# # Attention with adjacency bias, then normalized graph layers

A Trainium2 kernel in raw Bass, and a series of changes to it. Each change is traced through the code, then its result is given.

For each head the kernel scores 1354 queries against 1354 keys, adds twice the adjacency matrix, takes a softmax and sums the values, then runs normalized graph layers. The tensor engine scores pairs of blocks 17 passes ahead so that the vector engine can reduce them to row maxima. Each of three batches per group is closed by `batch_max`, transposed by `turn_max`, split into three bf16 parts by `split_max` and copied by SP into rows 96 to 98 of `q_sb`. The 33 steps of a group then score, exponentiate and weight the values through a six-slot ring, with the bias added or multiplied as `KIND` says. Cumulative semaphore counts, scaled by the loop trip `it`, order the engines and the copies.

## The inputs

The reference program's inputs, by name, type and shape:

~~~text
x: float32 [1354, 128]
adj: float32 [1354, 1354]
L0_gnn_Wq: float32 [1024, 128]
L0_gnn_Wk: float32 [1024, 128]
L0_gnn_Wv: float32 [1024, 128]
L0_gnn_Wo: float32 [128, 1024]
L1_gnn_W: float32 [128, 128]
L1_gnn_b: float32 [128]
L2_gnn_kernel: float32 [128, 128]
L2_gnn_bias: float32 [128]
L3_gnn_v_node_feats: float32 [4096, 128]
L3_gnn_uv_W1: float32 [128, 128]
L3_gnn_uv_b1: float32 [128]
L3_gnn_uv_W2: float32 [128, 128]
L3_gnn_uv_b2: float32 [128]
L3_gnn_uv_W3: float32 [128, 128]
L3_gnn_uv_b3: float32 [128]
L3_gnn_vu_W1: float32 [128, 128]
L3_gnn_vu_b1: float32 [128]
L3_gnn_vu_W2: float32 [128, 128]
L3_gnn_vu_b2: float32 [128]
L3_gnn_vu_W3: float32 [128, 128]
L3_gnn_vu_b3: float32 [128]
~~~

## The kernel

This version passes the check below. Parts that the changes do not touch are left out, as marked.

~~~python
from contextlib import ExitStack
import concourse.bass as bass
from concourse import mybir
F32 = mybir.dt.float32
BF16 = mybir.dt.bfloat16
ALU = mybir.AluOpType
ACT = mybir.ActivationFunctionType
AX = mybir.AxisListType
N = 1354
D = 128
H = 8
P = 128
T = -(-N // P)
NPAD = T * P
KROWS = -(-N // T)
NKEYS = [KROWS if t < N - T * (KROWS - 1) else KROWS - 1 for t in range(T)]
RP = [min(P, N - P * i) for i in range(T)]
G = N * D
SCALE = float(D) ** -0.5
EPS = 1e-5
HG = 4
NG = D // HG
CW = [452, 452, 450]
C0 = [0, 452, 904]
MW = 452
M0 = [0, 451, 902]
NC = len(CW)
STEPS = NC * T
PAIRS = HG * T * NC // 2
BATCHES = [(0, 4), (4, 4), (8, T - 8)]
SLOTS = PAIRS + len(BATCHES)
PARTS = 3
SROWS = PARTS * PARTS * H
ZROWS = 96
MAXROWS = ZROWS + PARTS
ALLROWS = MAXROWS + PARTS
V1 = H + 1
RING = 6
LAG = 4
ACT_LEAD = RING
DVE_LEAD = RING
AHEAD = 17
ADD, MUL, PE = "a", "m", "p"
KIND = "mammamammammammamammammammamammam"
assert len(KIND) == STEPS
A_PAIRS, P_PAIRS = 0, 4
STEP_PAIRS = {ADD: A_PAIRS, PE: P_PAIRS}
_fixed = sum(STEP_PAIRS.get(x, 0) for x in KIND)
_rest = PAIRS - _fixed
_muls = KIND.count(MUL)
PAIRS_IN = []
for _s, _k in enumerate(KIND):
    _m = KIND[:_s].count(MUL)
    PAIRS_IN.append(STEP_PAIRS[_k] if _k != MUL else (_m + 1) * _rest // _muls - _m * _rest // _muls)
PASS_PAIRS = [PAIRS_IN[(w - AHEAD) % STEPS] for w in range(STEPS)]
PAIR_FROM = [sum(PASS_PAIRS[:w]) for w in range(STEPS + 1)]
BATCH_END = [next(w for w in range(STEPS) if 2 * PAIR_FROM[w] >= (i + n) * HG * NC) for i, n in BATCHES[:-1]] + [STEPS]
ADDS = KIND.count(ADD)
EXPS = STEPS - ADDS
MULS = KIND.count(MUL)
PLANS = {ADD: ["0123V", "01P23V", "0P12P3V"], MUL: ["0123V", "01P23V", "0P12P3V", "0P1P2P3V", "0P1P2P3PV"],
         PE: ["0123V", "01P23V", "0P12P3V", "0P1P2P3V", "0P1P2P3PV"]}
def slot_of(z):
    g, w = divmod(z, STEPS)
    return 0 if z == 0 else SLOTS * g + PAIR_FROM[w] + sum(w > e for e in [0] + BATCH_END[:-1]) - 1
def batch_before(z):
    g, w = divmod(z, STEPS)
    if z and w == 0:
        return len(BATCHES) * g - 1
    return len(BATCHES) * g + BATCH_END.index(w) if w in BATCH_END else None
def plan(u, maxing):
    p = 9
    items = []
    for x in PLANS[kind(u)][PAIRS_IN[u % STEPS]]:
        if x != "P":
            items.append(x)
        elif maxing:
            p += 1
            items.append(p)
    return items
def adds_before(u):
    return u // STEPS * ADDS + KIND[: u % STEPS].count(ADD)
def muls_before(u):
    return u // STEPS * MULS + KIND[: u % STEPS].count(MUL)
def exps_before(u):
    return u // STEPS * (STEPS - ADDS) + (u % STEPS - KIND[: u % STEPS].count(ADD))
def slot(u):
    return u % (2 * STEPS) % RING
def last_user(u):
    return next(v for v in range(u - 1, u - 2 * RING - 1, -1) if slot(v) == slot(u))
def kind(u):
    return KIND[u % STEPS]
UV, VU = (2, 3, 4), (5, 6, 7)
PROPS = [("x", (0,), "silu"), ("out", (0,), "silu"), ("x", (1,), "relu"),
         ("x", UV, "leaky"), ("out", VU, "leaky"), ("out", UV, "leaky"), ("out", VU, "leaky"), ("out", UV, "leaky")]
NORM_AFTER = {1: 1, 2: 2, 7: 3}
def wave(layers):
    return [(st, c - st) for c in range(NC + layers) for st in range(layers + 1) if 0 <= c - st < NC]
def build(nc, x, adj, wqkv, wo, weights, biases, out):
    ctx = ExitStack()
    with ctx:
        def sem(name):
            return ctx.enter_context(nc.semaphore(name))
        def sb(name, shape, dt):
            return ctx.enter_context(nc.sbuf_tensor(name, shape, dt))
        qk_parts = nc.dram_tensor("qk_parts", [2, PARTS, H, G], BF16, kind="Internal").ap()
        v_rows = nc.dram_tensor("v_rows", [G * V1], F32, kind="Internal").ap()
        x_cols = nc.dram_tensor("x_cols", [D, N], F32, kind="Internal").ap()
        att = nc.dram_tensor("att", [V1, G], F32, kind="Internal").ap()
        adjT = sb("adjT", [P, T, N], F32)
        ident = sb("ident", [P, P], F32)
        ident2 = sb("ident2", [P, P], F32)
        v_sb = sb("v_sb", [P, 2, HG, T * V1], F32)
        o_sb = sb("o_sb", [P, 2, 452], F32)
        maxes = sb("maxes", [P, 2 * PAIRS], F32)
        negmax = sb("negmax", [P, P], F32)
        rowrem = sb("rowrem", [16, P], F32)
        rowparts = sb("rowparts", [16, len(BATCHES), PARTS, P], BF16)
        biasrow = sb("biasrow", [PARTS, NPAD], BF16)
        ones3 = sb("ones3", [PARTS, KROWS], BF16)
        epst = sb("epst", [P, 1], F32)
        avg = sb("avg", [P, P], F32)
        EBSZ = MULS * 452
        QSZ, KSZ = 2 * HG * NPAD // 2, 2 * HG * N // 2
        RSZ = RING * HG * 452
        arena = sb("arena", [P, EBSZ + QSZ + KSZ + RSZ], F32)
        EB0, Q0, K0, R0 = 0, EBSZ, EBSZ + QSZ, EBSZ + QSZ + KSZ
        def carve(at, shape, rows=P, dt=F32):
            size = 1
            for n in shape:
                size *= n
            words = size if dt == F32 else size // 2
            v = arena[0:rows, at:at + words]
            if dt != F32:
                v = v.bitcast(dt)
            if len(shape) == 1:
                return v
            names = "abcd"[: len(shape)]
            return v.rearrange(f"p ({' '.join(names)}) -> p {' '.join(names)}",
                               **{k: n for k, n in zip(names, shape)})
        ebias = carve(EB0, [MULS, 452])
        q_sb = carve(Q0, [2, HG, NPAD], P, BF16)
        k_sb = carve(K0, [2, HG, N], P, BF16)
        ring = carve(R0, [RING, HG, 452])
# ... lines 145 to 148 left out
        w_nat = carve(R0, [3, H, D])
        parts = [carve(R0 + 3072 + 1536 * i, [PARTS, 1024], P, BF16) for i in range(2)]
        v_out = [carve(R0 + 6144, [P, V1]), carve(EB0 + T * D + 5120, [P, V1])]
        xT0 = carve(R0 + 6144 + P * V1, [NPAD])
        adj_nat = [carve(R0 + NPAD * i, [NPAD]) for i in range(2)]
        assert 6144 + P * V1 + NPAD <= RSZ and T * D + 5120 + P * V1 <= EBSZ and 2 * NPAD <= 3072
        at = 0
        oT = carve(0, [H, N]); at += H * N
# ... lines 157 to 171 left out
        ps = ctx.enter_context(nc.psum_tensor("ps", [P, 8, 512], F32))
        ST_BANK, PV_BANK = 4, 7
        s_ident = sem("s_ident")
        w_loaded = [sem(f"w_loaded{i}") for i in range(3)]
        x_loaded = sem("x_loaded")
        small_loaded = sem("small_loaded")
        fill = sem("fill")
        wt_ready = sem("wt_ready")
        wt_read = sem("wt_read")
        proj_ready = sem("proj_ready")
        proj_read = sem("proj_read")
        rem1_ready = sem("rem1_ready")
        part2_ready = sem("part2_ready")
        part3_ready = sem("part3_ready")
        parts_stored = [sem(f"parts_stored{i}") for i in range(2)]
        v_stored = [sem(f"v_stored{i}") for i in range(2)]
        adj_loaded = [sem(f"adj_loaded{i}") for i in range(2)]
        adjt_ready = sem("adjt_ready")
        adjt_read = sem("adjt_read")
        bmax_ready = sem("bmax_ready")
        brow_ready = sem("brow_ready")
        brow_step = sem("brow_step")
        brow_copied = sem("brow_copied")
        bb_ready = sem("bb_ready")
        eb_sum = sem("eb_sum")
        eb_ready = sem("eb_ready")
        pv_clear = sem("pv_clear")
        qk_loaded = [sem(f"qk_loaded{i}") for i in range(2)]
        v_loaded = [sem(f"v_loaded{i}") for i in range(2)]
        maxrow_loaded = [sem(f"maxrow_loaded{i}") for i in range(len(BATCHES))]
        s_ready = sem("s_ready")
        s_read = sem("s_read")
        negmax_ready = sem("negmax_ready")
        split_step = sem("split_step")
        st_ready = sem("st_ready")
        exps_done = sem("exps_done")
        adds_done = sem("adds_done")
        sbexp_done = sem("sbexp_done")
        mults_done = sem("mults_done")
        pv_done = sem("pv_done")
        o_copied = sem("o_copied")
        o_stored = [sem(f"o_stored{i}") for i in range(2)]
        xt_stored = sem("xt_stored")
        xt_loaded = sem("xt_loaded")
        wo_loaded = sem("wo_loaded")
        wot_ready = sem("wot_ready")
        wot_read = sem("wot_read")
        on_loaded = [sem(f"on_loaded{i}") for i in range(3)]
        rsum_ready = sem("rsum_ready")
        on_ready = sem("on_ready")
        ot_ready = sem("ot_ready")
        ot_read = sem("ot_read")
        y_ready = sem("y_ready")
        z_ready = sem("z_ready")
        mean_ready = sem("mean_ready")
        cen_ready = sem("cen_ready")
        sq_ready = sem("sq_ready")
        var_ready = sem("var_ready")
        std_ready = sem("std_ready")
# ... lines 231 to 241 left out
        N_ADJ = 3
        TB = [(0, 4), (4, 4), (8, T - 8)]
        @block.sync
        def _(sp):
# ... lines 246 to 250 left out
            def load_adj(i):
                if i == 0:
                    sp.wait_ge(wt_ready, 9)
                    sp.wait_ge(wt_read, 9)
                    sp.dma_start(x_cols, xT0[:, 0:N]).then_inc(xt_stored, 16)
                if i >= 2:
                    sp.wait_ge(adjt_ready, N_ADJ * (i - 1))
                    sp.wait_ge(bmax_ready, i - 1)
                sp.dma_start(adj_nat[i % 2][0:RP[i], 0:N], adj[P * i:P * i + RP[i], :]).then_inc(adj_loaded[i % 2], 16)
            for i in range(2):
                load_adj(i)
            for i in range(T):
                r = RP[i]
                for w in range(2):
                    e = 2 * i + w
                    sp.wait_ge(part3_ready, e + 1)
                    for k in range(PARTS):
                        sp.dma_start(qk_parts[w, k, :, P * P * i:P * P * i + r * P].rearrange("h (r j) -> r h j", j=P),
                                     parts[e % 2][0:r, k, :].rearrange("p (h j) -> p h j", h=H)).then_inc(parts_stored[e % 2], 16)
                sp.wait_ge(proj_read, 3 * i + 3)
                sp.dma_start(v_rows[P * P * V1 * i:P * V1 * (P * i + r)].rearrange("(r j) -> r j", j=P * V1),
                             v_out[i % 2][0:r, :, :].rearrange("p j h -> p (j h)")).then_inc(v_stored[i % 2], 16)
            for i in range(2):
                sp.wait_ge(parts_stored[i], 48 * T)
                sp.wait_ge(v_stored[i], 16 * len(range(i, T, 2)))
            def load_qk(g, par):
                for b in range(PARTS):
                    sp.dma_start(q_sb[24 * b:24 * b + 24, par, :, 0:N],
                                 qk_parts[0].rearrange("k h g -> (k h) g")[:, bass.ds(g * (HG * N), HG * N)]
                                 .rearrange("r (a n) -> r a n", a=HG)).then_inc(qk_loaded[par], 16)
                    for a in range(PARTS):
                        sp.dma_start(k_sb[24 * b + 8 * a:24 * b + 8 * a + 8, par, :, :].rearrange("r a n -> r (a n)"),
                                     qk_parts[1, b, :, bass.ds(g * (HG * N), HG * N)]).then_inc(qk_loaded[par], 16)
            def load_v(g, par):
                src = v_rows[bass.ds(g * (HG * N * V1), HG * N * V1)].rearrange("(a m) -> a m", a=HG)
                full = (KROWS - 1) * T * V1
                sp.dma_start(v_sb[0:KROWS - 1, par, :, :],
                             src[:, 0:full].rearrange("a (p x) -> p a x", x=T * V1)).then_inc(v_loaded[par], 16)
                sp.dma_start(v_sb[KROWS - 1:KROWS, par, :, 0:V1], src[:, full:full + V1].rearrange("(o a) x -> o a x", o=1)).then_inc(v_loaded[par], 16)
            def maxrows(it, beta):
                gbase, b = divmod(beta, len(BATCHES))
                i0, n = BATCHES[b]
                sp.wait_ge(split_step, it * (6 * len(BATCHES)) + (3 * beta + 3))
                for k in range(PARTS):
                    for a in range(HG):
                        row = q_sb[ZROWS + k:ZROWS + k + 1, gbase % 2, a, P * i0:P * (i0 + n)]
                        sp.dma_start(row.rearrange("o (i j) -> o i j", j=P),
                                     rowparts[a * n:(a + 1) * n, b, k, :]).then_inc(maxrow_loaded[b], 16)
            def store(g, q, c, cnt):
                sp.wait_ge(o_copied, cnt + 1)
                for a in range(HG):
                    sp.dma_start(att[:, bass.ds(g * (HG * N) + (a * N + C0[c]), CW[c])],
                                 o_sb[32 * a:32 * a + V1, q % 2, 0:CW[c]]).then_inc(o_stored[q % 2], 16)
            sp.wait_ge(fill, 4)
            load_qk(0, 0)
            load_qk(1, 1)
            load_v(0, 0)
            load_v(1, 1)
            for i in range(2, T):
                load_adj(i)
            sp.wait_ge(brow_step, 4)
            for k in range(PARTS):
                sp.dma_start(biasrow[k:k + 1, :].rearrange("o (i j) -> o i j", j=P), rowparts[0:T, 0, k, :]).then_inc(brow_copied, 16)
                for par in range(2):
                    for a in range(HG):
                        sp.dma_start(q_sb[MAXROWS + k:MAXROWS + k + 1, par, a, :].rearrange("o (i j) -> o i j", j=P),
                                     rowparts[0:T, 0, k, :]).then_inc(brow_copied, 16)
            maxrows(0, 0)
            def group(it, par, more_qk, more_max):
                g = it * 2 + par
                for c in range(NC - 1):
                    maxrows(it, 3 * par + c + 1)
                    store(g, NC * par + c, c, it * (2 * NC) + (NC * par + c + 1))
                if more_max:
                    maxrows(it, 3 * par + 3)
                if more_qk:
# ... lines 327 to 347 left out
            for n in range(8):
                sp.dma_start(wts[:, n, :], weights[n]).then_inc(small_loaded, 16)
                sp.dma_start(bia[:, n:n + 1], biases[n].rearrange("(d o) -> d o", o=1)).then_inc(small_loaded, 16)
            sp.wait_ge(nat_read, NC * (len(PROPS) + 1))
            full = (KROWS - 1) * T
            sp.dma_start(out[0:full, :].rearrange("(p t) d -> p t d", t=T), nat[0:KROWS - 1, :, :]).then_inc(out_stored, 16)
# ... lines 354 to 356 left out
        def _(pool):
# ... lines 358 to 366 left out
            def mults(it, u):
                c, t = divmod(u % STEPS, T)
                pool.wait_ge(exps_done, it * (2 * HG * EXPS) + HG * (exps_before(u) + 1))
                w = ring[0:NKEYS[t], slot(u), :, 0:CW[c]]
                e = ebias[0:NKEYS[t], muls_before(u % STEPS), 0:CW[c]].unsqueeze(1).to_broadcast([NKEYS[t], HG, CW[c]])
                nc.gpsimd.tensor_tensor(w, w, e, ALU.mult).then_inc(mults_done, 1)
            with pool.Fori(0, NG // 2) as it:
                for u in range(2 * STEPS):
                    if kind(u) == MUL:
                        mults(it, u)
        @block.scalar
        def _(act):
# ... lines 379 to 408 left out
            for i in range(T):
                for b, (t0, nt) in enumerate(TB):
                    n = N_ADJ * i + b
                    act.wait_ge(adjt_ready, n + 1)
# ... lines 413 to 415 left out
            for m in range(MULS):
                act.wait_ge(eb_sum, m + 1)
                s = [s for s in range(STEPS) if kind(s) == MUL][m]
                e = ebias[0:NKEYS[s % T], m, 0:CW[s // T]]
                nc.scalar.activation(e, e, ACT.Exp).then_inc(eb_ready, 1)
            def exps(it, u):
                c, t = divmod(u % STEPS, T)
                if kind(u) == ADD:
                    return
                if last_user(u) >= 0 or not isinstance(it, int) or it > 0:
                    act.wait_ge(pv_done, it * (2 * STEPS) + (last_user(u) + 1))
                for a in range(HG):
                    j = HG * u + a
                    act.wait_ge(st_ready, it * (2 * HG * STEPS) + (j + 1))
                    nc.scalar.activation(ring[0:NKEYS[t], slot(u), a, 0:CW[c]], ps[0:NKEYS[t], ST_BANK + j % 3, 0:CW[c]],
                                         ACT.Exp).then_inc(exps_done, 1)
            def sbexps(it, u):
                if kind(u) != ADD:
                    return
                c, t = divmod(u % STEPS, T)
                act.wait_ge(adds_done, it * (2 * HG * ADDS) + HG * (adds_before(u) + 1))
                w = ring[0:NKEYS[t], slot(u), :, 0:CW[c]]
                nc.scalar.activation(w, w, ACT.Exp).then_inc(sbexp_done, 1)
            def copy_sums(it, q):
                act.wait_ge(pv_done, it * (2 * STEPS) + T * (q + 1))
                act.wait_ge(o_stored[q % 2], it * (64 * NC) + (64 * (q // 2) + 16))
                nc.scalar.activation(o_sb[0:96 + V1, q % 2, 0:CW[q % NC]], ps[0:96 + V1, PV_BANK, 0:CW[q % NC]],
                                     ACT.Copy).then_inc(o_copied, 1)
# ... lines 444 to 447 left out
            def body(it, last):
                for xx in range(2 * STEPS):
                    u = xx + ACT_LEAD
                    if xx % T == T - 1:
                        copy_sums(it, xx // T)
                    if u < 2 * STEPS or not last:
                        exps(it, u)
                    if u - 1 < 2 * STEPS or not last:
                        sbexps(it, u - 1)
# ... lines 457 to 470 left out
            def norm(k):
                def std(c):
                    act.wait_ge(var_ready, NC * k + c + 1)
                    nc.scalar.activation(sq[:, C0[c]:C0[c] + CW[c]], ps[:, 7, 0:CW[c]], ACT.Sqrt, bias=epst[:]).then_inc(std_ready, 1)
                for c in range(NC):
                    act.wait_ge(cen_ready, NC * k + c + 1)
                    cs = slice(C0[c], C0[c] + CW[c])
                    nc.scalar.activation(sq[:, cs], cen[:, cs], ACT.Square).then_inc(sq_ready, 1)
                    if c:
                        std(c - 1)
                std(NC - 1)
            def naturals(k, rows):
                for b, (t0, nt) in enumerate(TB):
                    n = NC * k + b
                    act.wait_ge(nat_ready, n + 1)
                    nc.scalar.activation(nat[0:KROWS, t0:t0 + nt, :],
                                         ps[0:KROWS, 5 + b, 0:nt * D].rearrange("p (t d) -> p t d", d=D),
                                         ACT.Copy).then_inc(nat_read, 1)
            norm(0)
            dense = 0
            for k, (src, layers, fn) in enumerate(PROPS):
                naturals(k, None)
                for st, c in wave(len(layers)):
                    cs = slice(C0[c], C0[c] + CW[c])
                    if st == 0:
# ... lines 496 to 506 left out
                if k in NORM_AFTER:
                    norm(NORM_AFTER[k])
            naturals(len(PROPS), None)
        @block.vector
        def _(dve):
            def third(e):
                r = RP[e // 2]
                dve.wait_ge(part2_ready, e + 1)
                nc.vector.tensor_tensor(parts[e % 2][0:r, 2, :], rem[e % 2][0:r, :], parts[e % 2][0:r, 1, :],
                                        ALU.subtract).then_inc(part3_ready, 1)
# ... lines 517 to 520 left out
            nc.vector.memset(ones3[:], 1.0).then_inc(fill, 1)
            nc.vector.memset(q_sb[0:64, :, :, N:NPAD], 0.0)
            nc.vector.memset(q_sb[64:96, :, :, :], 0.0).then_inc(fill, 1)
            nc.vector.memset(k_sb[64:96, :, :, :], 0.0)
            nc.vector.memset(k_sb[96:128, :, :, :], 1.0).then_inc(fill, 1)
            nc.vector.memset(v_sb[:], 0.0).then_inc(fill, 1)
            for i in range(2):
                nc.vector.memset(o_sb[:, i, :], 0.0).then_inc(o_stored[i], 16)
            for b in range(len(BATCHES)):
                nc.vector.memset(rowparts[:, b, :, :], 0.0).then_inc(maxrow_loaded[b], 16)
            dve.wait_ge(wt_ready, 9)
            for i in range(2):
# ... lines 533 to 550 left out
            dve.wait_ge(brow_ready, 1)
            nc.vector.tensor_scalar(rowparts[0:T, 0, 0, :], ps[0:T, 6, 0:P], 2.0, None, ALU.mult).then_inc(brow_step, 1)
            dve.wait_ge(brow_step, 1)
            nc.vector.scalar_tensor_tensor(out=rowrem[0:T, :], in0=ps[0:T, 6, 0:P], scalar=2.0, in1=rowparts[0:T, 0, 0, :],
                                           op0=ALU.mult, op1=ALU.subtract).then_inc(brow_step, 1)
            dve.wait_ge(brow_step, 2)
            nc.vector.tensor_copy(rowparts[0:T, 0, 1, :], rowrem[0:T, :]).then_inc(brow_step, 1)
            dve.wait_ge(brow_step, 3)
            nc.vector.tensor_tensor(rowparts[0:T, 0, 2, :], rowrem[0:T, :], rowparts[0:T, 0, 1, :], ALU.subtract).then_inc(brow_step, 1)
            dve.wait_ge(v_stored[1], 16 * len(range(1, T, 2)))
            dve.wait_ge(adjt_read, N_ADJ * T)
            for m, s in enumerate(s for s in range(STEPS) if kind(s) == MUL):
                c, t = divmod(s, T)
                dve.wait_ge(bb_ready, c + 1)
                nc.vector.scalar_tensor_tensor(out=ebias[0:NKEYS[t], m, 0:CW[c]], in0=adjT[0:NKEYS[t], t, C0[c]:C0[c] + CW[c]],
                                               scalar=2.0, in1=ps[0:NKEYS[t], c, 0:CW[c]], op0=ALU.mult,
                                               op1=ALU.add).then_inc(eb_sum, 1)
            nc.vector.memset(ps[:, PV_BANK, :], 0.0).then_inc(o_copied, 1)
            def max_pair(it, z, p):
                sl = slot_of(z) + p
                col = 2 * (PAIR_FROM[z % STEPS] + p)
                dve.wait_ge(s_ready, it * (2 * SLOTS) + (sl + 1))
                nc.vector.tensor_reduce(maxes[:, col:col + 2], ps[:, 2 * (sl % 2):2 * (sl % 2) + 2, 0:MW], op=ALU.max,
                                        axis=AX.X).then_inc(s_read, 1)
            def batch_max(it, z):
                beta = batch_before(z + 1)
                if beta is None:
                    return
                i0, n = BATCHES[beta % 3]
                dve.wait_ge(s_read, it * (2 * SLOTS) + (slot_of(z) + PASS_PAIRS[z % STEPS]))
                nc.vector.tensor_reduce(negmax[:, 0:HG * n].rearrange("p (a i) -> p i a", i=n),
                                        maxes[:, HG * NC * i0:HG * NC * (i0 + n)].rearrange("p (i a c) -> p i a c", a=HG, c=NC),
                                        op=ALU.max, axis=AX.X, negate=True).then_inc(negmax_ready, 1)
            def split_max(it, z, sl):
                beta = batch_before(z)
                gbase, b = divmod(beta, len(BATCHES))
                n = HG * BATCHES[b][1]
                src = ps[0:n, 2 * (sl % 2), 0:P]
                dve.wait_ge(s_ready, it * (2 * SLOTS) + (sl + 1))
                if isinstance(it, int) and it == 0 and beta == 0:
                    dve.wait_ge(brow_copied, 16 * PARTS * (1 + 2 * HG))
                dve.wait_ge(maxrow_loaded[b], it * 384 + (192 * gbase + 16))
                nc.vector.tensor_copy(rowparts[0:n, b, 0, :], src).then_inc(split_step, 1)
                dve.wait_ge(split_step, it * (6 * len(BATCHES)) + (3 * beta + 1))
                nc.vector.tensor_tensor(rowrem[0:n, :], src, rowparts[0:n, b, 0, :], ALU.subtract).then_inc(s_read, 1)
                dve.wait_ge(s_read, it * (2 * SLOTS) + (sl + 1))
                nc.vector.tensor_copy(rowparts[0:n, b, 1, :], rowrem[0:n, :]).then_inc(split_step, 1)
                dve.wait_ge(split_step, it * (6 * len(BATCHES)) + (3 * beta + 2))
                nc.vector.tensor_tensor(rowparts[0:n, b, 2, :], rowrem[0:n, :], rowparts[0:n, b, 1, :],
                                        ALU.subtract).then_inc(split_step, 1)
            def add_bias(it, u, a):
                c, t = divmod(u % STEPS, T)
                if a == 0 and (last_user(u) >= 0 or not isinstance(it, int) or it > 0):
                    dve.wait_ge(pv_done, it * (2 * STEPS) + (last_user(u) + 1))
                j = HG * u + a
                dve.wait_ge(st_ready, it * (2 * HG * STEPS) + (j + 1))
                nc.vector.scalar_tensor_tensor(
                    out=ring[0:NKEYS[t], slot(u), a, 0:CW[c]], in0=adjT[0:NKEYS[t], t, C0[c]:C0[c] + CW[c]],
                    scalar=2.0, in1=ps[0:NKEYS[t], ST_BANK + j % 3, 0:CW[c]], op0=ALU.mult,
                    op1=ALU.add).then_inc(adds_done, 1)
            def step(it, u, maxing, scoring=True):
                z = u + AHEAD
                for x in plan(u, maxing) if scoring else [p + 10 for p in range(PASS_PAIRS[z % STEPS])]:
                    if not isinstance(x, str):
                        max_pair(it, z, x - 10)
                    elif x != "V" and kind(u) == ADD:
                        add_bias(it, u, int(x))
                if maxing:
                    batch_max(it, z)
                if batch_before(z) is not None and (maxing or z == 2 * STEPS):
                    split_max(it, z, slot_of(z) + (PASS_PAIRS[z % STEPS] if maxing else 0))
            for u in range(-AHEAD, 0):
# ... lines 623 to 641 left out
                def close(c):
                    cs = slice(C0[c], C0[c] + CW[c])
                    dve.wait_ge(std_ready, NC * k + c + 1)
                    nc.vector.reciprocal(sq[:, cs], sq[:, cs]).then_inc(inv_ready, 1)
                    dve.wait_ge(inv_ready, NC * k + c + 1)
                    nc.vector.tensor_tensor(xT[:, cs], cen[:, cs], sq[:, cs], ALU.mult).then_inc(x_ready, 1)
# ... lines 648 to 657 left out
            def projected(c):
                dve.wait_ge(y_ready, c + 1)
                return ps[:, 6 + c % 2, 0:CW[c]] if c < 2 else ps[:, 0, 0:CW[c]]
# ... lines 661 to 666 left out
            lk = 0
            for k, (src, layers, fn) in enumerate(PROPS):
                for st, c in wave(len(layers)):
                    if st == 0:
                        continue
                    dense += 1
                    if fn == "leaky":
                        cs = slice(C0[c], C0[c] + CW[c])
                        dst = out_sb if st == len(layers) else mid[st - 1]
                        dve.wait_ge(act_done, dense)
                        nc.vector.scalar_tensor_tensor(out=dst[:, cs], in0=leak[:, cs], scalar=0.01, in1=leak[:, cs],
# ... lines 678 to 685 left out
        def _(pe):
            pe.wait_ge(s_ident, 2)
            for b in range(9):
                if b == 0:
                    pe.wait_ge(x_loaded, 32)
                elif b % 2 == 1 and b >= 3:
                    pe.wait_ge(w_loaded[(b - 3) // 2], 16)
                if b >= 8:
# ... lines 694 to 713 left out
                    last.then_inc(proj_ready, 1)
            pe.wait_ge(proj_read, 3 * T)
            for i in range(T):
                pe.wait_ge(adj_loaded[i % 2], 16 * (i // 2 + 1))
                if i == 0:
                    pe.wait_ge(fill, 7)
                cols = adj_nat[i % 2][0:RP[i], 0:T * KROWS].rearrange("p (m t) -> p t m", t=T)
                for b, (t0, nt) in enumerate(TB):
                    n = N_ADJ * i + b
                    if n >= 6:
                        pe.wait_ge(adjt_read, n - 5)
                    for t in range(t0, t0 + nt):
                        last = nc.tensor.transpose(ps[0:KROWS, n % 6, P * (t - t0):P * (t - t0) + RP[i]], cols[:, t, :],
                                                   ident[0:RP[i], 0:RP[i]])
                    last.then_inc(adjt_ready, 1)
            pe.wait_ge(bmax_ready, T)
            nc.tensor.transpose(ps[:, 6, 0:P], negmax[:], ident[:]).then_inc(brow_ready, 1)
            pe.wait_ge(brow_copied, 16 * PARTS * (1 + 2 * HG))
            pe.wait_ge(adjt_read, N_ADJ * T)
            for c in range(NC):
                nc.tensor.matmul(ps[0:KROWS, c, 0:CW[c]], ones3[:], biasrow[:, C0[c]:C0[c] + CW[c]], start=True,
                                 stop=True).then_inc(bb_ready, 1)
            def score_pair(it, z, p):
                gbase, w = divmod(z, STEPS)
                par = gbase % 2
                sl = slot_of(z) + p
                if not (isinstance(it, int) and it == 0 and sl < 2):
                    pe.wait_ge(s_read, it * (2 * SLOTS) + (sl - 1))
                if PAIR_FROM[w] + p == 0:
                    pe.wait_ge(qk_loaded[par], it * 192 + 192 * (gbase // 2 + 1))
                for e in range(2):
                    i, rest = divmod(2 * (PAIR_FROM[w] + p) + e, HG * NC)
                    a, c = divmod(rest, NC)
                    last = nc.tensor.matmul(ps[:, 2 * (sl % 2) + e, 0:MW], q_sb[0:ZROWS, par, a, P * i:P * i + P],
                                            k_sb[0:ZROWS, par, a, M0[c]:M0[c] + MW], start=True, stop=True)
                last.then_inc(s_ready, 1)
            def turn_max(it, z, sl):
                pe.wait_ge(s_read, it * (2 * SLOTS) + (sl - 1))
                pe.wait_ge(negmax_ready, it * (2 * len(BATCHES)) + (batch_before(z) + 1))
                nc.tensor.transpose(ps[:, 2 * (sl % 2), 0:P], negmax[:], ident[:]).then_inc(s_ready, 1)
            def scores(it, u, a):
                s = u % STEPS
                par = u // STEPS % 2
                c, t = divmod(s, T)
                rows = MAXROWS if kind(u) == MUL else ALLROWS
                if t == 0 and a == 0:
                    pe.wait_ge(maxrow_loaded[c], it * 384 + (192 * (u // STEPS + 1) + 16))
                j = HG * u + a
                jb = j - 3
                if jb >= 0 or not isinstance(it, int) or it > 0:
                    ub = jb // HG
                    if kind(ub) != ADD:
                        pe.wait_ge(exps_done, it * (2 * HG * EXPS) + (HG * exps_before(ub) + jb % HG + 1))
                    else:
                        pe.wait_ge(adds_done, it * (2 * HG * ADDS) + (HG * adds_before(ub) + jb % HG + 1))
                bank = ps[0:NKEYS[t], ST_BANK + j % 3, 0:CW[c]]
                last = nc.tensor.matmul(bank, k_sb[0:rows, par, a, t:t + T * (NKEYS[t] - 1) + 1:T],
                                        q_sb[0:rows, par, a, C0[c]:C0[c] + CW[c]], start=True, stop=kind(u) != PE)
                if kind(u) == PE:
                    last = nc.tensor.matmul(bank, ident2[0:NKEYS[t], 0:NKEYS[t]], adjT[0:NKEYS[t], t, C0[c]:C0[c] + CW[c]],
                                            start=False, stop=True)
                last.then_inc(st_ready, 1)
            def values(it, u):
                s = u % STEPS
                par = u // STEPS % 2
                c, t = divmod(s, T)
                if kind(u) == MUL:
                    pe.wait_ge(mults_done, it * (2 * MULS) + (muls_before(u) + 1))
                elif kind(u) == PE:
                    pe.wait_ge(exps_done, it * (2 * HG * EXPS) + HG * (exps_before(u) + 1))
                else:
                    pe.wait_ge(sbexp_done, it * (2 * ADDS) + (adds_before(u) + 1))
                if s == 0:
                    pe.wait_ge(v_loaded[par], it * 32 + 32)
                if t == 0:
# ... lines 789 to 794 left out
            def step(it, u, maxing, scoring, with_values):
                z = u + AHEAD
                for x in plan(u, maxing):
                    if not isinstance(x, str):
                        score_pair(it, z, x - 10)
                    elif x == "V":
                        if with_values:
                            values(it, u - LAG)
                    elif scoring:
                        scores(it, u, int(x))
                if batch_before(z) is not None and (maxing or z == 2 * STEPS):
                    turn_max(it, z, slot_of(z) + (PASS_PAIRS[z % STEPS] if maxing else 0))
            pe.wait_ge(eb_sum, MULS)
# ... lines 808 to 842 left out
                def var(c):
                    pe.wait_ge(sq_ready, NC * k + c + 1)
                    if c:
                        pe.wait_ge(std_ready, NC * k + c)
                    nc.tensor.matmul(ps[:, 7, 0:CW[c]], avg[:], sq[:, C0[c]:C0[c] + CW[c]], start=True, stop=True).then_inc(var_ready, 1)
# ... lines 848 to 855 left out
            def naturals(k, src):
                cols = src[:, 0:T * KROWS].rearrange("p (m t) -> p t m", t=T)
                for b, (t0, nt) in enumerate(TB):
                    for t in range(t0, t0 + nt):
                        last = nc.tensor.transpose(ps[0:KROWS, 5 + b, P * (t - t0):P * (t - t0) + D], cols[:, t, :], ident[:])
                    last.then_inc(nat_ready, 1)
# ... lines 862 to 864 left out
            norms = 1
            for k, (src, layers, fn) in enumerate(PROPS):
                if src == "x":
                    pe.wait_ge(x_ready, NC * norms)
# ... lines 869 to 872 left out
                naturals(k, xT if src == "x" else out_sb)
                for st, c in wave(len(layers)):
                    cs = slice(C0[c], C0[c] + CW[c])
                    if st == 0:
                        if k and c == 0:
                            pe.wait_ge(agg_read, NC * k)
                        for t in range(T):
                            if c == 0 and t in (0, 4, 8):
                                pe.wait_ge(nat_read, NC * k + t // 4 + 1)
                            last = nc.tensor.matmul(ps[:, c, 0:CW[c]], nat[0:KROWS, t, :], adjT[0:KROWS, t, cs],
# ... lines 883 to 899 left out
            pe.wait_ge(x_ready, NC * norms)
            naturals(len(PROPS), xT)
def dense_index(k, st, c):
    before = sum(NC * len(layers) for _, layers, _ in PROPS[:k])
    order = [x for x in wave(len(PROPS[k][1])) if x[0]]
    return before + order.index((st, c))
def lk_before(dense):
    n = 0
    total = 0
    for _, layers, fn in PROPS:
        size = NC * len(layers)
        take = min(size, max(0, dense - total))
        if fn == "leaky":
            n += take
        total += size
    return n
_WEIGHTS = ["L1_gnn_W", "L2_gnn_kernel"] + [f"L3_gnn_{d}_W{i}" for d in ("uv", "vu") for i in (1, 2, 3)]
_BIASES = ["L1_gnn_b", "L2_gnn_bias"] + [f"L3_gnn_{d}_b{i}" for d in ("uv", "vu") for i in (1, 2, 3)]
def kernel(**inputs):
# ... lines 919 to 923 left out
    def arg(name):
        a = np.ascontiguousarray(inputs[name])
        arrays["in_" + name] = a
        return nc.dram_tensor("in_" + name, a.shape, mybir.dt.from_np(a.dtype), kind="ExternalInput").ap()
# ... lines 928 to 932 left out
    out = nc.dram_tensor("out", (N, D), F32, kind="ExternalOutput").ap()
# ... lines 934 to 937 left out
~~~

## The check

Each version is built for the chip and then run in the instruction-level simulator with its race detector on. The run must end, and the outputs must be finite and agree with the reference within bounds. A version can fail by a data race (a PSUM bank conflict among them), a semaphore race, a deadlock, NaN or inf, wrong values, a read of memory that it has not written, or a refusal by the build. The simulator fills memory that was never written with NaN and refuses most reads of bytes that still belong to an earlier tile.

## Change 1, to the kernel above

This one passes the check and is taken as given; a later change starts from it.

~~~diff
--- before.py
+++ after.py
@@ -58,8 +58,10 @@
 ADDS = KIND.count(ADD)
 EXPS = STEPS - ADDS
 MULS = KIND.count(MUL)
-PLANS = {ADD: ["0123V", "01P23V", "0P12P3V"], MUL: ["0123V", "01P23V", "0P12P3V", "0P1P2P3V", "0P1P2P3PV"],
-         PE: ["0123V", "01P23V", "0P12P3V", "0P1P2P3V", "0P1P2P3PV"]}
+A_PLANS = ["0123V", "01P23V", "0P12P3V"]
+M_PLANS = ["0123V", "01P23V", "0P12P3V", "0P1P2P3V", "0P1P2P3PV"]
+P_PLANS = ["0123V", "01P23V", "0P12P3V", "0P1P2P3V", "0P1P2P3PV"]
+PLANS = {ADD: A_PLANS, MUL: M_PLANS, PE: P_PLANS}
 def slot_of(z):
     g, w = divmod(z, STEPS)
     return 0 if z == 0 else SLOTS * g + PAIR_FROM[w] + sum(w > e for e in [0] + BATCH_END[:-1]) - 1
~~~

## Change 2, to the kernel above

~~~diff
--- before.py
+++ after.py
@@ -589,7 +589,7 @@
                 dve.wait_ge(s_ready, it * (2 * SLOTS) + (sl + 1))
                 if isinstance(it, int) and it == 0 and beta == 0:
                     dve.wait_ge(brow_copied, 16 * PARTS * (1 + 2 * HG))
-                dve.wait_ge(maxrow_loaded[b], it * 384 + (192 * gbase + 16))
+                dve.wait_ge(maxrow_loaded[b], it * 32 + (16 * gbase + 16))
                 nc.vector.tensor_copy(rowparts[0:n, b, 0, :], src).then_inc(split_step, 1)
                 dve.wait_ge(split_step, it * (6 * len(BATCHES)) + (3 * beta + 1))
                 nc.vector.tensor_tensor(rowrem[0:n, :], src, rowparts[0:n, b, 0, :], ALU.subtract).then_inc(s_read, 1)
~~~

The change lowers the count of `maxrow_loaded[b]` that `split_max` awaits to 16 per group, while `maxrows` keeps its twelve copies per batch. Two things are to be checked: whether every copy that reads the batch's slice of `rowparts` has finished before `split_max` rewrites it, and whether the wait in `scores` on `maxrow_loaded[c]` precedes, in the tensor engine's order, the `turn_max` that `split_max` awaits.

After the memset `maxrow_loaded[b]` holds 16, and `maxrows` adds 12 copies × 16 = 192 per group, each reading `rowparts[a * n:(a + 1) * n, b, k, :]`. For `gbase` 1 of the first trip the lowered wait asks for 32, which one copy supplies, so this line alone proves nothing about the other eleven. `split_max` first waits on `s_ready`, however, for the increment that `turn_max` makes.

`BATCH_END` is [12, 25, 33], so with `AHEAD = 17` the turns of group 1 stand in steps 28, 41 and 49. `scores` waits for 208 on the three semaphores in steps 0, 11 and 22, earlier in the tensor engine's program. The Trainium skill's page "TensorE: Matmul & The Clock Gate" says that matmuls start and complete in program order.

When the turn's `s_ready` arrives, 208 has therefore been reached, the twelve reads are over, and 32 is already met. Later groups repeat this distance, and group 0 needs only the memset's 16 and `brow_copied`.

Verdict: it passes the check.

Result: the version passed the check.

## Change 3, to the kernel above

~~~diff
--- before.py
+++ after.py
@@ -41,7 +41,7 @@
 DVE_LEAD = RING
 AHEAD = 17
 ADD, MUL, PE = "a", "m", "p"
-KIND = "mammamammammammamammammammamammam"
+KIND = "aammammammammammammammammmammmmaa"
 assert len(KIND) == STEPS
 A_PAIRS, P_PAIRS = 0, 4
 STEP_PAIRS = {ADD: A_PAIRS, PE: P_PAIRS}
@@ -54,7 +54,7 @@
     PAIRS_IN.append(STEP_PAIRS[_k] if _k != MUL else (_m + 1) * _rest // _muls - _m * _rest // _muls)
 PASS_PAIRS = [PAIRS_IN[(w - AHEAD) % STEPS] for w in range(STEPS)]
 PAIR_FROM = [sum(PASS_PAIRS[:w]) for w in range(STEPS + 1)]
-BATCH_END = [next(w for w in range(STEPS) if 2 * PAIR_FROM[w] >= (i + n) * HG * NC) for i, n in BATCHES[:-1]] + [STEPS]
+BATCH_END = [next(w for w in range(STEPS + 1) if 2 * PAIR_FROM[w] >= (i + n) * HG * NC) for i, n in BATCHES]
 ADDS = KIND.count(ADD)
 EXPS = STEPS - ADDS
 MULS = KIND.count(MUL)
~~~

The change reorders `KIND` so that it begins and ends with two adds, and computes every entry of `BATCH_END` by one search. Two things are to be checked: whether `BATCH_END`, `slot_of` and `batch_before` still place each batch once, after its last pair, and whether the `qk_loaded` wait in `score_pair` is still issued before a group's first pair, whichever pass holds it.

This `KIND` has 21 `m` and 12 `a`; `PAIRS` stays 66 and `SLOTS` 69. Step 15 is `m`, so `PASS_PAIRS[32]` is 3, `PAIR_FROM[32]` is 63 and only `PAIR_FROM[33]` reaches 66: `BATCH_END` is [12, 26, 33]. `w` never equals 33, so `batch_before` names the last batch only at `w == 0` of the next group.

The slots run on without a gap: pass 32 takes 65 to 67, the turn in pass 33 takes 68, and pass 34 starts at 69. The closing `batch_max` waits for `s_read` 68, after the last pair. The turns fall in steps -5, 9 and 16, ahead of the `scores` in 0, 11 and 22 that use them.

Step 16 is `a`, so `PASS_PAIRS[0]` is 0 and a group's first pair comes in pass 1. There `PAIR_FROM[1] + 0` is 0, so `score_pair` waits on `qk_loaded[par]`, 192 per load of twelve copies. The later pairs, and the group's `scores` 16 steps on, follow that wait in the tensor engine's program.

Verdict: it passes the check.

Result: the version passed the check.

## Change 4, on top of change 3

~~~diff
--- before.py
+++ after.py
@@ -739,7 +739,7 @@
                 sl = slot_of(z) + p
                 if not (isinstance(it, int) and it == 0 and sl < 2):
                     pe.wait_ge(s_read, it * (2 * SLOTS) + (sl - 1))
-                if PAIR_FROM[w] + p == 0:
+                if w == 0 and p == 0:
                     pe.wait_ge(qk_loaded[par], it * 192 + 192 * (gbase // 2 + 1))
                 for e in range(2):
                     i, rest = divmod(2 * (PAIR_FROM[w] + p) + e, HG * NC)
~~~

The change makes `score_pair` wait on `qk_loaded` when `w` and `p` are both zero, in place of when `PAIR_FROM[w] + p` is zero. Two things are to be checked: whether pass 0 of every group holds at least one pair under this `KIND`, and whether each read of `q_sb` and `k_sb` by a group's matmuls comes after a wait on that group's `qk_loaded` count.

`PASS_PAIRS[0]` is `PAIRS_IN[(0 - 17) % 33]`, the entry of step 16. In this `KIND` step 16 is `a` and `A_PAIRS` is 0, so pass 0 of every group is empty and `score_pair` is first called with `w = 1`, `p = 0`. `PAIR_FROM[1]` is also 0, so the test in the version it starts from held at that call. `w == 0 and p == 0` holds at no call.

`load_qk` fills half `par` of `q_sb` and `k_sb`, both carved from `arena`, with twelve SP copies of 16. The dead line would have asked for 384 on `qk_loaded[0]` at `gbase = 2` of the first trip: the second load of half 0, whose first pair lies in pass 67, step 50.

What `score_pair` still awaits there is `s_read`, which reports that the vector engine has read slot `sl - 2` in PSUM and says nothing of SP's copies. The first matmul then reads `k_sb[0:ZROWS, 0, 0, 0:452]` while the copy into its partitions 0 to 7 may still be writing: an unordered read of `arena`.

Verdict: it fails with a data race.

Result: the version failed with a data race.

~~~text
RaceCondition: Single-core race (core 0)
READ(arena) without proper synchronization with prior op WRITE(arena) that updates qk_loaded0 to 224, but this READ only waited on qk_loaded0 >= 0. The prior op is SDMA packets on HWDGE queue of SP (qSPDynamicHW) engines 0,1,2,3,4,5,6,7 (#206 on engine 0).
Prior Instruction I-391 :  SP DMACopy out=[dt.bfloat16@arena_set+30248:[[62776, 8], [1, 5416]], R64[SP_bcreg0_lo:SP_bcreg0_hi]] in=[dt.bfloat16@qk_parts_set:R[SP_tmp_389][[173312, 8], [1, 5416]], R64[SP_bcreg0_lo:SP_bcreg0_hi]] queue=qSPDynamicHW mode=Copy oob_is_err=True cce_op=AluOpType.bypass single_packet=False ant_dge_precooked=True  update:S[qk_loaded0]+=16
[cut]
~~~

## Change 5, to the kernel above

~~~diff
--- before.py
+++ after.py
@@ -589,7 +589,7 @@
                 dve.wait_ge(s_ready, it * (2 * SLOTS) + (sl + 1))
                 if isinstance(it, int) and it == 0 and beta == 0:
                     dve.wait_ge(brow_copied, 16 * PARTS * (1 + 2 * HG))
-                dve.wait_ge(maxrow_loaded[b], it * 384 + (192 * gbase + 16))
+                dve.wait_ge(maxrow_loaded[b], it * 96 + (48 * gbase + 16))
                 nc.vector.tensor_copy(rowparts[0:n, b, 0, :], src).then_inc(split_step, 1)
                 dve.wait_ge(split_step, it * (6 * len(BATCHES)) + (3 * beta + 1))
                 nc.vector.tensor_tensor(rowrem[0:n, :], src, rowparts[0:n, b, 0, :], ALU.subtract).then_inc(s_read, 1)
~~~

The change lowers the count of `maxrow_loaded[b]` that `split_max` awaits to 48 per group, with the copies in `maxrows` unchanged. Two things are to be checked: whether the waits that reach `split_max` through `s_ready` and `scores` cover all twelve copies of the batch's previous rows, and whether no copy can still be reading `rowparts` when `split_max` writes it.

`turn_max` increments `s_ready`, and `split_max` waits for that increment before it looks at `maxrow_loaded[b]`. With `BATCH_END` [12, 25, 33] and `AHEAD = 17`, the group 1 turns are issued in steps 28, 41 and 49. In steps 0, 11 and 22 the tensor engine has already waited in `scores` for `192 * (u // STEPS + 1) + 16` = 208: the memset's 16 and twelve copies of 16. Its matmuls run in program order, so the turn's increment follows that wait. All twelve copies are covered, and the 64 asked in `split_max` for `gbase` 1 is met when the line is reached.

A copy's full 16 arrives only after its data has landed, so at 208 the group 0 reads of slice `b` are over. Copies of other batches read other slices of `rowparts`. For `gbase` 0 of the first trip the wait is the memset's 16, and the bias copies out of slice 0 are held by `brow_copied`, 16 × 3 × 9 = 432. Group 1's turns stand 28, 30 and 27 steps after their `scores`, and later groups keep those distances, so `split_max` never writes under a reader.

Verdict: it passes the check.

Result: the version passed the check.

## Change 6, on top of change 2

~~~diff
--- before.py
+++ after.py
@@ -106,6 +106,8 @@
         qk_parts = nc.dram_tensor("qk_parts", [2, PARTS, H, G], BF16, kind="Internal").ap()
         v_rows = nc.dram_tensor("v_rows", [G * V1], F32, kind="Internal").ap()
         x_cols = nc.dram_tensor("x_cols", [D, N], F32, kind="Internal").ap()
+        max_rows = [nc.dram_tensor(f"max_rows{b}", [PARTS, HG * n, P], BF16, kind="Internal").ap()
+                    for b, (_, n) in enumerate(BATCHES)]
         att = nc.dram_tensor("att", [V1, G], F32, kind="Internal").ap()
         adjT = sb("adjT", [P, T, N], F32)
         ident = sb("ident", [P, P], F32)
@@ -199,6 +201,7 @@
         qk_loaded = [sem(f"qk_loaded{i}") for i in range(2)]
         v_loaded = [sem(f"v_loaded{i}") for i in range(2)]
         maxrow_loaded = [sem(f"maxrow_loaded{i}") for i in range(len(BATCHES))]
+        maxrow_stored = sem("maxrow_stored")
         s_ready = sem("s_ready")
         s_read = sem("s_read")
         negmax_ready = sem("negmax_ready")
@@ -291,11 +294,10 @@
                 gbase, b = divmod(beta, len(BATCHES))
                 i0, n = BATCHES[b]
                 sp.wait_ge(split_step, it * (6 * len(BATCHES)) + (3 * beta + 3))
-                for k in range(PARTS):
-                    for a in range(HG):
-                        row = q_sb[ZROWS + k:ZROWS + k + 1, gbase % 2, a, P * i0:P * (i0 + n)]
-                        sp.dma_start(row.rearrange("o (i j) -> o i j", j=P),
-                                     rowparts[a * n:(a + 1) * n, b, k, :]).then_inc(maxrow_loaded[b], 16)
+                sp.dma_start(max_rows[b].rearrange("k x j -> x k j"), rowparts[0:HG * n, b, :, :]).then_inc(maxrow_stored, 16)
+                sp.wait_ge(maxrow_stored, it * (32 * len(BATCHES)) + 16 * (beta + 1))
+                sp.dma_start(q_sb[ZROWS:MAXROWS, gbase % 2, :, P * i0:P * (i0 + n)],
+                             max_rows[b].rearrange("k (a i) j -> k a (i j)", a=HG)).then_inc(maxrow_loaded[b], 16)
             def store(g, q, c, cnt):
                 sp.wait_ge(o_copied, cnt + 1)
                 for a in range(HG):
@@ -757,7 +759,7 @@
                 c, t = divmod(s, T)
                 rows = MAXROWS if kind(u) == MUL else ALLROWS
                 if t == 0 and a == 0:
-                    pe.wait_ge(maxrow_loaded[c], it * 384 + (192 * (u // STEPS + 1) + 16))
+                    pe.wait_ge(maxrow_loaded[c], it * 32 + (16 * (u // STEPS + 1) + 16))
                 j = HG * u + a
                 jb = j - 3
                 if jb >= 0 or not isinstance(it, int) or it > 0:
~~~

The change sends the split rows through a DRAM buffer, `max_rows`, with one store and one load per batch, and lowers the `scores` wait to match. Two things are to be checked: whether the counts awaited on `maxrow_stored` and `maxrow_loaded` equal what the two copies add, and whether each row reaches its part, head and columns in `q_sb` before `max_rows` and `rowparts` are reused.

In `maxrows` the store adds 16 to `maxrow_stored`, and SP at once waits for `it * (32 * len(BATCHES)) + 16 * (beta + 1)`. A trip's 96 is six batches of 16, and `beta` runs 0 once, then 1 to 6 in each trip that another follows, so each wait is the exact sum with one store in flight. The load adds 16 to `maxrow_loaded[b]` per group, over the memset's 16. `scores` asks for 32 in group 0 and 48 in group 1, plus 32 per trip; `split_max` asks for the sum up to the previous group. Both are full sums.

Row `a * n + i` of part `k` goes to `max_rows[b][k, a * n + i, :]`, and `k (a i) j -> k a (i j)` puts it in row `ZROWS + k`, head `a`, columns from `P * (i0 + i)`. The load starts after its store's full 16, so it reads landed bytes.

The next `split_max` of batch `b` awaits that load before it rewrites `rowparts`. SP's next store into `max_rows[b]` awaits that `split_max` through `split_step`. Neither buffer is overwritten under a reader.

Verdict: it passes the check.

Result: the version passed the check.

## Change 7, on top of change 3

~~~diff
--- before.py
+++ after.py
@@ -54,7 +54,7 @@
     PAIRS_IN.append(STEP_PAIRS[_k] if _k != MUL else (_m + 1) * _rest // _muls - _m * _rest // _muls)
 PASS_PAIRS = [PAIRS_IN[(w - AHEAD) % STEPS] for w in range(STEPS)]
 PAIR_FROM = [sum(PASS_PAIRS[:w]) for w in range(STEPS + 1)]
-BATCH_END = [next(w for w in range(STEPS + 1) if 2 * PAIR_FROM[w] >= (i + n) * HG * NC) for i, n in BATCHES]
+BATCH_END = [next(w for w in range(STEPS) if 2 * PAIR_FROM[w] >= (i + n) * HG * NC) for i, n in BATCHES[:-1]] + [STEPS]
 ADDS = KIND.count(ADD)
 EXPS = STEPS - ADDS
 MULS = KIND.count(MUL)
~~~

The change sets the last entry of `BATCH_END` to `STEPS` directly and searches only for the earlier entries. Two things are to be checked: whether the last batch's final pair under this `KIND` is scored and reduced before the `batch_max` that closes it, and whether `slot_of` and `batch_before` give the tensor and vector engines the same slots around the start of a group.

Under this `KIND` step 15 is `m`, so `PASS_PAIRS[32]` is 3 and `PAIR_FROM[32]` is 63: the last three pairs lie in pass 32. The fixed entry is 33, so `BATCH_END` is [12, 26, 33]. `batch_max` closes the last batch when `batch_before(z + 1)` names it, at `z = 32`. `slot_of(32)` is 63 + 2 = 65, and it waits for `s_read` 65 + 3 = 68. That covers 66 pairs and the two earlier turns, so every column of `maxes` that it reads has been written.

`slot_of` uses `BATCH_END[:-1]`, [12, 26], so the fixed entry does not enter it. Pass 32 takes slots 65 to 67. In pass 33 `w` is 0, `slot_of` gives 69 - 1 = 68 and `PASS_PAIRS[0]` is 0, so `turn_max` and `split_max` both take slot 68. Pass 34 gives 69 + 0 + 1 - 1 = 69 for the next group's first pair.

`batch_before(33)` returns 2 by the `w == 0` line, and since `w` never reaches 33 no other pass repeats that batch. Both engines call the same functions, so their slots agree.

Verdict: it passes the check.

Result: the version passed the check.

## Change 8, on top of change 1

~~~diff
--- before.py
+++ after.py
@@ -759,7 +759,7 @@
                 c, t = divmod(s, T)
                 rows = MAXROWS if kind(u) == MUL else ALLROWS
                 if t == 0 and a == 0:
-                    pe.wait_ge(maxrow_loaded[c], it * 384 + (192 * (u // STEPS + 1) + 16))
+                    pe.wait_ge(maxrow_loaded[c], it * 96 + (48 * (u // STEPS + 1) + 16))
                 j = HG * u + a
                 jb = j - 3
                 if jb >= 0 or not isinstance(it, int) or it > 0:
~~~

The change lowers the count of `maxrow_loaded[c]` that `scores` awaits to 48 per group plus 16, with the copies in `maxrows` unchanged. Two things are to be checked: whether that count is reached only once all twelve copies of the batch have landed in `q_sb`, and whether no other wait of the tensor engine is needed before `scores` reads rows `ZROWS` to `MAXROWS`.

`maxrow_loaded[0]` gets 16 from the memset of `rowparts`. `maxrows(0, 0)` then issues twelve copies, three parts by four heads, each adding 16 with no wait between them, 208 in the end. In step 0 of the first trip `scores` now asks for 48 + 16 = 64, the worth of three copies.

All twelve are in flight on one semaphore. The Trainium skill's page "DMA: Bandwidth & Descriptors" states that when copies share a semaphore, a later one's early completions can fill the count awaited for an earlier one. So 64 names no particular three: the wait may pass while any of the twelve is still moving.

The other waits in `scores`, on `exps_done` or `adds_done` for tile `j - 3`, free a PSUM bank and say nothing of these rows. The first matmul reads `q_sb` rows 0 to 98 of head 0, whose second and third parts are the fifth and ninth copies and may not be there. `split_max` keeps 192 per group and still guards `rowparts`; the fault is this wait on `maxrow_loaded[0]`.

Verdict: it fails with a semaphore race.

Result: the version failed with a semaphore race.

~~~text
SemaphoreRace: PE (I-5421) waits for semaphore $134 maxrow_loaded0 >= 64, which can be met by SP (I-261) (incremented it to 32), SP (I-262) (incremented it to 48), SP (I-263) (incremented it to 64) and also by SP (I-270) (incremented it to 176), SP (I-271) (incremented it to 192), SP (I-272) (incremented it to 208): on hardware the wait may pass after either.
~~~

## Change 9, to the kernel above

~~~diff
--- before.py
+++ after.py
@@ -757,7 +757,7 @@
                 c, t = divmod(s, T)
                 rows = MAXROWS if kind(u) == MUL else ALLROWS
                 if t == 0 and a == 0:
-                    pe.wait_ge(maxrow_loaded[c], it * 384 + (192 * (u // STEPS + 1) + 16))
+                    pe.wait_ge(maxrow_loaded[c], it * 32 + (16 * (u // STEPS + 1) + 16))
                 j = HG * u + a
                 jb = j - 3
                 if jb >= 0 or not isinstance(it, int) or it > 0:
~~~

The change lowers the count of `maxrow_loaded[c]` that `scores` awaits to 16 per group plus 16, while `maxrows` and `split_max` stay as they are. Two things are to be checked: whether the awaited count implies that every head's and part's row of the batch is in `q_sb`, and whether the wait in `split_max` still protects `rowparts` without the former count in `scores`.

The memset leaves `maxrow_loaded[0]` at 16, and `maxrows(0, 0)` issues twelve copies of 16 without a wait between them. In step 0 of the first trip `scores` asks for 16 + 16 = 32 where the full sum is 208. One copy's worth passes it, and that may come from the first issued or from the last.

A batch 0 copy has `n = 4` as its slowest dimension on both sides. By the Trainium skill's page "DMA: Bandwidth & Descriptors" such a copy uses 4 DMA engines, and SP writes the other 12 increments at once. Two issues give 16 + 12 + 12 = 40, so 32 can be passed with no row landed. The count implies nothing about any head or part, and the matmul that reads rows `ZROWS` to `MAXROWS` of `q_sb` is unordered with the copies.

`split_max` still waits for `it * 384 + (192 * gbase + 16)`, the memset and every copy of the earlier groups, before it writes slice `b`. `rowparts` therefore stays guarded without `scores`. The break is the wait on `maxrow_loaded[0]` in `scores`.

Verdict: it fails with a semaphore race.

Result: the version failed with a semaphore race.

~~~text
SemaphoreRace: PE (I-5421) waits for semaphore $134 maxrow_loaded0 >= 32, which can be met by SP (I-261) (incremented it to 32) and also by SP (I-272) (incremented it to 208): on hardware the wait may pass after either.
~~~
